# A change to a kernel

A Trainium2 kernel in raw Bass. Each change is traced through the code before it is run; then its result is given, and at the end why.

## The inputs

From the reference program:

~~~python
kernel_name = 'mk_rec_standalone_d1_rec_r8_054f4d'
~~~

The reference program's inputs, by name, type and shape:

~~~text
r_sequence_ids: int32 [1024, 200]
r_retrieved_indices: int32 [1024, 50]
L0_rec_item_embeddings: float32 [12500, 512]
L0_rec_W_rec: float32 [512, 512]
L0_rec_b_rec: float32 [512]
L0_rec_gate_W: float32 [512, 1024]
L0_rec_gate_b: float32 [512]
L0_rec_proj_W: float32 [12500, 512]
L0_rec_proj_b: float32 [12500]
~~~

## The kernel

This version passes the check below.

~~~python
from contextlib import ExitStack
import concourse.bass as bass
from concourse import mybir
ACT = mybir.ActivationFunctionType
ALU = mybir.AluOpType
AX = mybir.AxisListType
F32 = mybir.dt.float32
F32R = mybir.dt.float32r
F16 = mybir.dt.float16
BF16 = mybir.dt.bfloat16
I32 = mybir.dt.int32
P = 128
BATCH, SEQ, TOPK, ITEMS, HID = 1024, 200, 50, 12500, 512
KT = HID // P
HI = -(-ITEMS // P)
SEQ_B = SEQ - P
ROWS_B = SEQ_B + TOPK
COLS_B = 2 * HI
VALID = P
CHUNK = 256
CHUNKS = BATCH // CHUNK
BT = CHUNK // P
G = 8
GROUPS = CHUNK // G
QUAD = G // 2
E_UNITS = HI // 2
E_LOOPS, E_REST = divmod(E_UNITS, 4)
NCOL = 500
NBLK = ITEMS // NCOL
W_UNITS = 2 * NBLK
PAIRS = NBLK // 2
EARLY = GROUPS - 2 * PAIRS
assert E_REST == 1 and NBLK == 2 * PAIRS + 1 and HI % 2 == 0 and ROWS_B <= P
RAW = 4
E_PER = [sum((u + 2) % RAW == s for u in range(E_UNITS)) for s in range(RAW)]
W_PER = [sum(w % RAW == s for w in range(W_UNITS)) for s in range(RAW)]
EVEN, ODD = PAIRS + 1, PAIRS
def e_loads(c, slot, i):
    return (E_PER[slot] + W_PER[slot]) * c + i + 1
def w_loads(c, slot, i):
    return (E_PER[slot] + W_PER[slot]) * c + E_PER[slot] + i + 1
EXPONENT, LEAST, RAISED, INVERSE = 255 << 23, 15 << 23, 14 << 23, 254 << 23
STEPS = 3 * KT + 1 + 2 + 6
def build(nc, ids_a, ids_b, emb, w_rec, b_rec, w_gate, b_gate, w_proj, b_proj, out):
    out_v = out.rearrange("(c b p) n -> c p b n", b=BT, p=P)
    with ExitStack() as ctx:
        def sb(name, shape, dt):
            return ctx.enter_context(nc.sbuf_tensor(name, shape, dt))
        def sem(name):
            return ctx.enter_context(nc.semaphore(name))
        counts = sb("counts", [P, HI, 2 * CHUNK], BF16)
        raw = sb("raw", [P, RAW, 2 * HID], F32)
        e_high = sb("e_high", [P, 4, HID], F16)
        e_low = sb("e_low", [P, 4, HID], F16)
        w_high = sb("w_high", [P, 4, NCOL], F32R)
        w_low = sb("w_low", [P, 4, NCOL], F32R)
        onehot = sb("onehot", [P, 2, (2 * P + 3 * HI) * G], BF16)
        ramp = sb("ramp", [P, VALID + HI, G], BF16)
        stage_mem = sb("stage_mem", [P, KT * HID], F32)
        bias_mem = sb("bias_mem", [P, KT * CHUNK], F32)
        wrec_sb = sb("wrec_sb", [P, KT, HID], F32)
        wgate_user = sb("wgate_user", [P, KT, HID], F32)
        user = sb("user", [P, KT, CHUNK], F32)
        mix_high = sb("mix_high", [P, KT, CHUNK], F32R)
        mix_low = sb("mix_low", [P, KT, CHUNK], F32R)
        raw_ids = sb("raw_ids", [P, 2, CHUNK], I32)
        ids = sb("ids", [P, 5, CHUNK], BF16)
        mask = sb("mask", [P, 2, CHUNK], BF16)
        recip = sb("recip", [P, CHUNK], F32)
        ones = sb("ones", [P, P], BF16)
        brec_sb = sb("brec_sb", [P, KT], F32)
        bgate_sb = sb("bgate_sb", [P, KT], F32)
        row = sb("row", [P, 1], I32)
        is_hist = sb("is_hist", [P, 1], F32)
        wrap = sb("wrap", [P, 1], F32)
        retr_valid = sb("retr_valid", [P, 1], F32)
        abs_sums = sb("abs_sums", [P, HI], F32)
        exponent = sb("exponent", [P, 2], I32)
        unscale = sb("unscale", [P, HI], I32)
        scale = sb("scale", [P, HI], I32)
        scale_f, unscale_f = scale[:, :].bitcast(F32), unscale[:, :].bitcast(F32)
        def flat(t):
            return t[:, :, :].rearrange("p a b -> p (a b)")
        def by_tile(view):
            return view.rearrange("p (k b) -> p k b", k=KT)
        pooled = by_tile(flat(e_high).bitcast(F32))
        gate = by_tile(flat(e_low).bitcast(F32))
        stage = stage_mem[:, 0:2 * BT * NCOL].rearrange("p (s b n) -> p s b n", s=2, b=BT)
        wgate_retr = stage_mem[:, :].rearrange("p (k n) -> p k n", k=KT)
        bias = bias_mem[:, 0:2 * NCOL].rearrange("p (s n) -> p s n", s=2)
        retrieved = by_tile(bias_mem[:, :])
        abs_out = bias_mem[:, 0:HID].bitcast(BF16).rearrange("p (t n) -> p t n", t=2)
        place, item = user[:, 0:2, :], user[:, 2:4, :].bitcast(I32)
        acc = ctx.enter_context(nc.psum_tensor("acc", [P, 4, 512], F32))
        table = ctx.enter_context(nc.psum_tensor("table", [P, 2, QUAD, 256], F32))
        lengths = table[:, 0, 0, 0:CHUNK]
        def onehots(slot):
            lo = onehot[:, slot, 0:2 * P * G].rearrange("p (f v g) -> p f v g", f=2, g=G)
            hi = onehot[:, slot, 2 * P * G:].rearrange("p (f v g) -> p f v g", f=3, g=G)
            return lo, hi
        ids_loaded = sem("ids_loaded")
        small_loaded = sem("small_loaded")
        raw_loaded = [sem(f"raw_loaded{s}") for s in range(RAW)]
        gate_loaded = sem("gate_loaded")
        bias_loaded = [sem(f"bias_loaded{s}") for s in range(2)]
        stored = [sem(f"stored{s}") for s in range(2)]
        ramps_ready = sem("ramps_ready")
        dve_step = sem("dve_step")
        ids_ready = sem("ids_ready")
        lengths_ready = sem("lengths_ready")
        abs_ready = sem("abs_ready")
        scale_ready = sem("scale_ready")
        onehot_ready = sem("onehot_ready")
        table_ready = sem("table_ready")
        table_taken = sem("table_taken")
        e_high_ready = sem("e_high_ready")
        e_low_ready = sem("e_low_ready")
        e_used = sem("e_used")
        pooled_ready = sem("pooled_ready")
        retr_ready = sem("retr_ready")
        user_done = sem("user_done")
        user_ready = sem("user_ready")
        gate_done = sem("gate_done")
        gate_ready = sem("gate_ready")
        mix_ready = sem("mix_ready")
        w_high_ready = sem("w_high_ready")
        w_low_ready = sem("w_low_ready")
        w_used = sem("w_used")
        logits_taken = sem("logits_taken")
        block = ctx.enter_context(nc.Block())
        @block.sync
        def _(sp):
            def load_ids(c):
                if not isinstance(c, int) or c > 0:
                    sp.wait_ge(ids_ready, c)
                for n, src in enumerate((ids_a, ids_b)):
                    sp.dma_start(raw_ids[:, n, :], src[:, bass.ds(c * CHUNK, CHUNK)]).then_inc(ids_loaded, 16)
            def load_e(u, slot):
                sp.dma_start(raw[:, slot, :], emb[bass.ds(u, 1)].rearrange("a p n -> p (a n)"))\
                    .then_inc(raw_loaded[slot], 16)
            def load_w(w, slot):
                sp.dma_start(raw[:, slot, 0:2 * NCOL], w_proj[bass.ds(w, 1)].rearrange("a p n -> p (a n)"))\
                    .then_inc(raw_loaded[slot], 16)
            def load_bias(n, slot):
                sp.dma_start(bias[:, slot, :], b_proj[bass.ds(n, 1), :].broadcast_to([P, NCOL]))\
                    .then_inc(bias_loaded[slot], 16)
            def store(c, n, slot):
                sp.wait_ge(logits_taken, NBLK * c + n + 1)
                sp.dma_start(out_v[c, :, :, bass.ds(n * NCOL, NCOL)], stage[:, slot, :, :])\
                    .then_inc(stored[slot], 16)
            def first_embeddings(c):
                for j in range(RAW):
                    if not isinstance(c, int) or c > 0:
                        sp.wait_ge(w_low_ready, 2 * W_UNITS * (c - 1) + 2 * (W_UNITS - 3 + j))
                    load_e(j, (j + 2) % RAW)
            def other_embeddings(c):
                with sp.Fori(1, E_LOOPS) as i:
                    for j in range(RAW):
                        sp.wait_ge(e_low_ready, HI * c + 2 * (4 * i + j - 3))
                        load_e(4 * i + j, (j + 2) % RAW)
                sp.wait_ge(e_low_ready, HI * c + 2 * (E_UNITS - 4))
                load_e(E_UNITS - 1, (E_UNITS + 1) % RAW)
            def load_gate(c):
                again = not isinstance(c, int) or c > 0
                if again:
                    sp.wait_ge(gate_done, KT * c)
                sp.dma_start(wgate_user[:, 0:2, :], w_gate[:, 0:2, :]).then_inc(gate_loaded, 16)
                if again:
                    sp.wait_ge(stored[0], 16 * EVEN * c)
                sp.dma_start(wgate_user[:, 2:4, :], w_gate[:, 2:4, :]).then_inc(gate_loaded, 16)
                if again:
                    sp.wait_ge(stored[1], 16 * ODD * c)
                sp.dma_start(wgate_retr, w_gate[:, KT:2 * KT, :]).then_inc(gate_loaded, 16)
            def first_projection(c):
                for j in range(RAW):
                    sp.wait_ge(e_low_ready, HI * c + min(2 * (E_UNITS - 2 + j), HI))
                    load_w(j, j)
            def logits(c):
                def load_block(i, b):
                    for h in range(2):
                        sp.wait_ge(w_low_ready, 2 * W_UNITS * c + 2 * (4 * i + 2 * b + h - 3))
                        load_w(4 * i + 2 * b + h, 2 * b + h)
                load_block(1, 0)
                sp.wait_ge(mix_ready, KT * (c + 1))
                load_bias(0, 0)
                load_bias(1, 1)
                with sp.Fori(1, PAIRS) as i:
                    for b in range(2):
                        load_block(i + b, 1 - b)
                        store(c, 2 * i - 2 + b, b)
                        load_bias(2 * i + b, b)
                store(c, NBLK - 3, 0)
                load_bias(NBLK - 1, 0)
            def last_stores(c):
                store(c, NBLK - 2, 1)
                store(c, NBLK - 1, 0)
            def turn(c, more):
                logits(c - 1)
                first_embeddings(c)
                last_stores(c - 1)
                if more:
                    load_ids(c + 1)
                other_embeddings(c)
                load_gate(c)
                first_projection(c)
            load_ids(0)
            first_embeddings(0)
            sp.dma_start(wrec_sb[:, :, :], w_rec).then_inc(small_loaded, 16)
            sp.dma_start(brec_sb[:, :], b_rec).then_inc(small_loaded, 16)
            sp.dma_start(bgate_sb[:, :], b_gate).then_inc(small_loaded, 16)
            load_ids(1)
            other_embeddings(0)
            load_gate(0)
            first_projection(0)
            with sp.Fori(1, CHUNKS - 1) as c:
                turn(c, True)
            turn(CHUNKS - 1, False)
            logits(CHUNKS - 1)
            last_stores(CHUNKS - 1)
            sp.wait_ge(stored[0], 16 * EVEN * CHUNKS)
            sp.wait_ge(stored[1], 16 * ODD * CHUNKS)
        @block.gpsimd
        def _(pool):
            nc.gpsimd.iota(row[:, :], pattern=[[0, 1]], base=0, channel_multiplier=1).then_inc(ramps_ready, 1)
            nc.gpsimd.iota(ramp[:, :, :], pattern=[[1, VALID + HI], [0, G]], base=0, channel_multiplier=0,
                           allow_small_or_imprecise_dtypes=True).then_inc(ramps_ready, 1)
            nc.gpsimd.memset(ones[:, :], 1.0).then_inc(ramps_ready, 1)
        @block.scalar
        def _(act):
            def abs_unit(i, j):
                slot = (j + 2) % RAW
                act.wait_ge(raw_loaded[slot], 16 * e_loads(0, slot, i + j // 4))
                for t in range(2):
                    tile = 8 * i + 2 * j + t
                    if not isinstance(tile, int) or tile >= 2:
                        act.wait_ge(abs_ready, tile - 1)
                    nc.scalar.activation(abs_out[:, t, :], raw[:, slot, t * HID:(t + 1) * HID], ACT.Abs,
                                         accum_out=abs_sums[:, bass.ds(tile, 1)]).then_inc(abs_ready, 1)
            def take_tables(c, g):
                for q in range(2):
                    act.wait_ge(table_ready, 2 * (GROUPS * c + g) + q + 1)
                    to = counts[:, :, :].rearrange("p h (w b) -> p w h b", w=2)
                    nc.scalar.activation(
                        to[:, :, :, bass.ds(g * G + q * QUAD, QUAD)],
                        table[:, q, :, 0:COLS_B].rearrange("p b (w h) -> p w h b", w=2),
                        ACT.Copy).then_inc(table_taken, 1)
            def high_e(c, i, j, wait_used):
                slot = (j + 2) % RAW
                act.wait_ge(raw_loaded[slot], 16 * e_loads(c, slot, i))
                for t in range(2):
                    tile = 8 * i + 2 * j + t
                    if wait_used or j >= 2:
                        act.wait_ge(e_used, HI * c + tile - 3)
                    nc.scalar.activation(e_high[:, (2 * j + t) % 4, :], raw[:, slot, t * HID:(t + 1) * HID],
                                         ACT.Copy, scale=scale_f[:, bass.ds(tile, 1)]).then_inc(e_high_ready, 1)
            def sums(c, first):
                def unit(i, j, wait_used=True):
                    if first:
                        abs_unit(i, j + 1)
                        act.wait_ge(scale_ready, 4 * i + j + 1)
                    high_e(c, i, j, wait_used)
                for j in range(1 if first else 0, 4):
                    unit(0, j, False)
                with act.Fori(1, E_LOOPS) as i:
                    for j in range(4):
                        unit(i, j)
                if first:
                    act.wait_ge(scale_ready, E_UNITS)
                high_e(c, E_LOOPS, 0, True)
            def high_w(c, i, b, wait_used):
                for k in range(KT):
                    slot = 2 * b + k // 2
                    if k % 2 == 0:
                        act.wait_ge(raw_loaded[slot], 16 * w_loads(c, slot, i))
                    if wait_used:
                        act.wait_ge(w_used, 2 * W_UNITS * c + 8 * i + 4 * b + k - 3)
                    nc.scalar.activation(w_high[:, k, :], raw[:, slot, k % 2 * NCOL:(k % 2 + 1) * NCOL],
                                         ACT.Copy).then_inc(w_high_ready, 1)
            def mix(c, tables):
                act.wait_ge(e_used, HI * (c + 1))
                for k in range(KT):
                    act.wait_ge(pooled_ready, KT * c + k + 1)
                    nc.scalar.activation(retrieved[:, k, :], acc[:, k, CHUNK:2 * CHUNK], ACT.Copy,
                                         scale=1.0 / TOPK).then_inc(retr_ready, 1)
                if tables:
                    take_tables(c + 1, 0)
                act.wait_ge(small_loaded, 48)
                for o in range(KT):
                    act.wait_ge(user_done, KT * c + o + 1)
                    nc.scalar.activation(user[:, o, :], acc[:, o, 0:CHUNK], ACT.Identity,
                                         bias=brec_sb[:, o:o + 1]).then_inc(user_ready, 1)
                if tables:
                    take_tables(c + 1, 1)
                high_w(c, 0, 0, False)
                for o in range(KT):
                    act.wait_ge(gate_done, KT * c + o + 1)
                    nc.scalar.activation(gate[:, o, :], acc[:, o, 0:CHUNK], ACT.Sigmoid,
                                         bias=bgate_sb[:, o:o + 1]).then_inc(gate_ready, 1)
                    if tables:
                        take_tables(c + 1, o + 2)
                if tables:
                    take_tables(c + 1, 6)
            def logits(c, tables):
                def block_of(i, b):
                    high_w(c, i, b, True)
                    if tables:
                        take_tables(c + 1, 2 * i + b + EARLY - 1)
                high_w(c, 0, 1, True)
                if tables:
                    take_tables(c + 1, EARLY - 1)
                    take_tables(c + 1, EARLY)
                with act.Fori(1, PAIRS) as i:
                    block_of(i, 0)
                    block_of(i, 1)
                high_w(c, PAIRS, 0, True)
                if tables:
                    take_tables(c + 1, GROUPS - 1)
            def turn(c):
                mix(c - 1, True)
                logits(c - 1, True)
                act.wait_ge(mix_ready, KT * c)
                sums(c, False)
            abs_unit(0, 0)
            abs_unit(0, 1)
            with act.Fori(0, GROUPS // 2 - 1) as i:
                take_tables(0, 2 * i)
                take_tables(0, 2 * i + 1)
            act.wait_ge(scale_ready, 1)
            high_e(0, 0, 0, False)
            take_tables(0, GROUPS - 2)
            take_tables(0, GROUPS - 1)
            sums(0, True)
            with act.Fori(1, CHUNKS - 1) as c:
                turn(c)
            turn(CHUNKS - 1)
            mix(CHUNKS - 1, False)
            logits(CHUNKS - 1, False)
        @block.vector
        def _(dve):
            base, taken = [0], [0]
            def then(ins):
                taken[0] += 1
                ins.then_inc(dve_step, 1)
                dve.wait_ge(dve_step, base[0] + taken[0])
            def clamp_ids(c):
                dve.wait_ge(ids_loaded, 32 * (c + 1))
                then(nc.vector.tensor_scalar(place[:, 1, :], raw_ids[:, 1, :], 0.0, wrap[:, :], ALU.is_lt, ALU.mult))
                nc.vector.tensor_scalar(place[:, 0, :], raw_ids[:, 0, :], -1.0, None, ALU.add)
                then(nc.vector.scalar_tensor_tensor(place[:, 1, :], raw_ids[:, 1, :], is_hist[:, :],
                                                    place[:, 1, :], ALU.subtract, ALU.add))
                then(nc.vector.tensor_scalar(item, place, 0.0, float(ITEMS - 1), ALU.max, ALU.min))
                nc.vector.tensor_scalar(mask[:, 0, :], raw_ids[:, 0, :], 0.0, None, ALU.not_equal)
                then(nc.vector.tensor_scalar(mask[:, 1, :], raw_ids[:, 1, :], 0.0, is_hist[:, :],
                                             ALU.not_equal, ALU.mult))
            def split_items(c):
                hi_part, lo_part = place.bitcast(I32), item
                then(nc.vector.tensor_scalar(hi_part, item, 7, None, ALU.logical_shift_right))
                then(nc.vector.tensor_scalar(lo_part, item, P - 1, None, ALU.bitwise_and))
                nc.vector.tensor_copy(ids[:, 0:2, :], lo_part)
                nc.vector.scalar_tensor_tensor(ids[:, 2:4, :], mask[:, :, :], float(VALID), hi_part,
                                               ALU.mult, ALU.add)
                nc.vector.tensor_scalar(ids[:, 4, :], hi_part[:, 1, :], retr_valid[:, :], None, ALU.add)\
                    .then_inc(ids_ready, 1)
                dve.wait_ge(ids_ready, c + 1)
            def make_onehots(c, g, slot, parts=(0, 1), free=True):
                if free and 0 in parts:
                    dve.wait_ge(table_ready, 2 * (GROUPS * c + g) - 2)
                for n in parts:
                    view = onehots(slot)[n]
                    values = (ramp[:, 0:P, :], ramp[:, VALID:VALID + HI, :])[n]
                    at = ids[:, (0, 2)[n]:(2, 5)[n], bass.ds(g * G, G)]
                    ins = nc.vector.tensor_tensor(view, values.unsqueeze(1).broadcast_to(list(view.shape)),
                                                  at.unsqueeze(2).broadcast_to(list(view.shape)), ALU.is_equal)
                    if n == 1:
                        ins.then_inc(onehot_ready, 1)
            def find_scales(i, j):
                two = bass.ds(8 * i + 2 * j, 2)
                dve.wait_ge(abs_ready, 8 * i + 2 * j + 2)
                then(nc.vector.tensor_scalar(exponent[:, :], abs_sums[:, two].bitcast(I32), EXPONENT, None,
                                             ALU.bitwise_and))
                then(nc.vector.tensor_scalar(unscale[:, two], exponent[:, :], float(LEAST), float(-RAISED),
                                             ALU.max, ALU.add))
                nc.vector.tensor_scalar(scale[:, two], unscale[:, two], -1.0, float(INVERSE), ALU.mult, ALU.add)\
                    .then_inc(scale_ready, 1)
            def low_e(c, i, j):
                slot = (j + 2) % RAW
                for t in range(2):
                    s = (2 * j + t) % 4
                    tile = bass.ds(8 * i + 2 * j + t, 1)
                    nc.vector.tensor_scalar(counts[:, tile, :], counts[:, tile, :], unscale_f[:, tile], None, ALU.mult)
                    dve.wait_ge(e_high_ready, HI * c + 8 * i + 2 * j + t + 1)
                    nc.vector.scalar_tensor_tensor(e_low[:, s, :], raw[:, slot, t * HID:(t + 1) * HID],
                                                   scale_f[:, tile], e_high[:, s, :], ALU.mult, ALU.subtract)\
                        .then_inc(e_low_ready, 1)
            def begin_sums(c, first):
                dve.wait_ge(table_taken, 2 * GROUPS * (c + 1))
                for j in range(2):
                    if first:
                        find_scales(0, j + 1)
                    low_e(c, 0, j)
            def sums(c, more, first):
                def a_round(i, js=range(4)):
                    for j in js:
                        if first:
                            find_scales(i, j + 1)
                        low_e(c, i, j)
                a_round(0, (2, 3))
                dve.wait_ge(lengths_ready, c + 1)
                then(nc.vector.tensor_scalar(recip[:, :], lengths, 1.0, None, ALU.max))
                then(nc.vector.reciprocal(recip[:, :], recip[:, :]))
                if more:
                    a_round(1)
                    clamp_ids(c + 1)
                    a_round(2)
                    split_items(c + 1)
                    a_round(3)
                    make_onehots(c + 1, 0, 0)
                    a_round(4)
                    make_onehots(c + 1, 1, 1)
                steps, done, begin = 8 if first else 0, base[0] + taken[0], 5 if more else 1
                with dve.Fori(begin, E_LOOPS) as i:
                    if first:
                        base[0], taken[0] = done + steps * (i - begin), 0
                    a_round(i)
                if first:
                    base[0], taken[0] = done + steps * (E_LOOPS - begin), 0
                low_e(c, E_LOOPS, 0)
            def low_w(c, i, b, ks):
                for k in ks:
                    dve.wait_ge(w_high_ready, 2 * W_UNITS * c + 8 * i + 4 * b + k + 1)
                    nc.vector.tensor_tensor(w_low[:, k, :], raw[:, 2 * b + k // 2, k % 2 * NCOL:(k % 2 + 1) * NCOL],
                                            w_high[:, k, :].bitcast(F32), ALU.subtract).then_inc(w_low_ready, 1)
            def mix(c, tables):
                dve.wait_ge(e_used, HI * (c + 1))
                for k in range(KT):
                    nc.vector.tensor_tensor(pooled[:, k, :], acc[:, k, 0:CHUNK], recip[:, :], ALU.mult)\
                        .then_inc(pooled_ready, 1)
                if tables:
                    make_onehots(c + 1, 2, 0)
                dve.wait_ge(user_ready, KT * (c + 1))
                then(nc.vector.tensor_tensor(pooled, user[:, :, :], retrieved, ALU.subtract))
                if tables:
                    make_onehots(c + 1, 3, 1)
                low_w(c, 0, 0, range(KT))
                for o in range(KT):
                    dve.wait_ge(gate_ready, KT * c + o + 1)
                    then(nc.vector.tensor_tensor(pooled[:, o, :], pooled[:, o, :], gate[:, o, :], ALU.mult))
                    then(nc.vector.tensor_tensor(pooled[:, o, :], pooled[:, o, :], retrieved[:, o, :], ALU.add))
                    then(nc.vector.tensor_copy(mix_high[:, o, :], pooled[:, o, :]))
                    nc.vector.tensor_tensor(mix_low[:, o, :], pooled[:, o, :], mix_high[:, o, :].bitcast(F32),
                                            ALU.subtract).then_inc(mix_ready, 1)
                    if tables:
                        make_onehots(c + 1, o + 4, o % 2)
            def take_logits(c, i, b, wait_stored=True):
                dve.wait_ge(w_used, 2 * W_UNITS * c + 4 * (2 * i + b + 1))
                dve.wait_ge(bias_loaded[b], 16 * ((EVEN, ODD)[b] * c + i + 1))
                if wait_stored:
                    dve.wait_ge(stored[b], 16 * ((EVEN, ODD)[b] * c + i))
                nc.vector.tensor_tensor(stage[:, b, :, :], acc[:, 2 * b:2 * b + 2, 0:NCOL],
                                        bias[:, b, :].unsqueeze(1).broadcast_to([P, BT, NCOL]), ALU.add)\
                    .then_inc(logits_taken, 1)
            def logits(c, tables, after):
                def block_of(i, b):
                    for half in range(2):
                        low_w(c, i, b, (2 * half, 2 * half + 1))
                        if tables:
                            make_onehots(c + 1, 2 * i + b + EARLY, b, (half,))
                low_w(c, 0, 1, (0, 1))
                if tables:
                    make_onehots(c + 1, EARLY, 0)
                low_w(c, 0, 1, (2, 3))
                if tables:
                    make_onehots(c + 1, EARLY + 1, 1)
                take_logits(c, 0, 0, False)
                block_of(1, 0)
                take_logits(c, 0, 1, False)
                block_of(1, 1)
                take_logits(c, 1, 0)
                with dve.Fori(2, PAIRS) as i:
                    block_of(i, 0)
                    take_logits(c, i - 1, 1)
                    block_of(i, 1)
                    take_logits(c, i, 0)
                low_w(c, PAIRS, 0, range(KT))
                take_logits(c, PAIRS - 1, 1)
                after()
                take_logits(c, PAIRS, 0)
            def turn(c, more):
                mix(c - 1, True)
                logits(c - 1, True, lambda: begin_sums(c, False))
                sums(c, more, False)
            dve.wait_ge(ramps_ready, 1)
            then(nc.vector.tensor_scalar(is_hist[:, :], row[:, :], float(SEQ_B), None, ALU.is_lt))
            then(nc.vector.tensor_scalar(wrap[:, :], is_hist[:, :], float(-ITEMS), float(ITEMS), ALU.mult, ALU.add))
            then(nc.vector.tensor_scalar(retr_valid[:, :], is_hist[:, :], float(-VALID), float(VALID),
                                         ALU.mult, ALU.add))
            clamp_ids(0)
            split_items(0)
            dve.wait_ge(ramps_ready, 3)
            make_onehots(0, 0, 0, free=False)
            make_onehots(0, 1, 1, free=False)
            find_scales(0, 0)
            with dve.Fori(1, GROUPS // 2) as i:
                for j in range(2):
                    make_onehots(0, 2 * i + j, j)
            begin_sums(0, True)
            sums(0, True, True)
            start = base[0] + taken[0]
            with dve.Fori(1, CHUNKS - 1) as c:
                base[0], taken[0] = start + STEPS * (c - 1), 0
                turn(c, True)
                assert taken[0] == STEPS
            base[0], taken[0] = start + STEPS * (CHUNKS - 2), 0
            turn(CHUNKS - 1, False)
            mix(CHUNKS - 1, False)
            logits(CHUNKS - 1, False, lambda: None)
        @block.tensor
        def _(pe):
            def tables(c, g, slot, wait_taken=True):
                lo, hi = onehots(slot)
                hi_of_b = hi[:, 1:3, :, :].rearrange("p f v g -> p (f v) g")
                pe.wait_ge(onehot_ready, GROUPS * c + g + 1)
                for q in range(2):
                    if wait_taken:
                        pe.wait_ge(table_taken, 2 * (GROUPS * c + g) + q - 1)
                    for j in range(QUAD):
                        u = q * QUAD + j
                        nc.tensor.matmul(table[:, q, j, 0:COLS_B], lo[0:ROWS_B, 1, :, u],
                                         hi_of_b[0:ROWS_B, :, u],
                                         start=True, stop=False)
                        last = nc.tensor.matmul(table[:, q, j, 0:HI], lo[:, 0, :, u], hi[:, 0, :, u],
                                                start=False, stop=True)
                    last.then_inc(table_ready, 1)
            def sum_tile(c, i, j, first=False, final=False):
                tile = 8 * i + j
                pe.wait_ge(e_low_ready, HI * c + tile + 1)
                for k in (2, 3, 0, 1):
                    if first and k == 0 and (not isinstance(c, int) or c > 0):
                        pe.wait_ge(logits_taken, NBLK * c)
                    for part in (e_high, e_low):
                        last = nc.tensor.matmul(
                            acc[:, k, :], part[:, j % 4, k * P:(k + 1) * P],
                            counts[:, bass.ds(tile, 1), :].rearrange("p a b -> p (a b)"),
                            start=first and part is e_high, stop=final and part is e_low)
                last.then_inc(e_used, 1)
            def sums(c):
                pe.wait_ge(table_taken, 2 * GROUPS * (c + 1))
                pe.wait_ge(ids_ready, c + 1)
                nc.tensor.matmul(lengths, ones[:, :], mask[:, 0, :], start=True, stop=False)
                nc.tensor.matmul(lengths, ones[:, :], mask[:, 1, :], start=False, stop=True)\
                    .then_inc(lengths_ready, 1)
                if not isinstance(c, int) or c > 0:
                    pe.wait_ge(logits_taken, NBLK * c - 1)
                for j in range(8):
                    sum_tile(c, 0, j, first=j == 0)
                with pe.Fori(1, E_LOOPS) as i:
                    for j in range(8):
                        sum_tile(c, i, j)
                sum_tile(c, E_LOOPS, 0)
                sum_tile(c, E_LOOPS, 1, final=True)
            def mix(c, with_tables):
                if with_tables:
                    tables(c + 1, 0, 0)
                pe.wait_ge(small_loaded, 48)
                pe.wait_ge(pooled_ready, KT * (c + 1))
                for o in range(KT):
                    pe.wait_ge(retr_ready, KT * c + o + 1)
                    for k in range(KT):
                        last = nc.tensor.matmul(acc[:, o, 0:CHUNK], wrec_sb[:, k, o * P:(o + 1) * P],
                                                pooled[:, k, :], start=k == 0, stop=k == KT - 1)
                    last.then_inc(user_done, 1)
                if with_tables:
                    tables(c + 1, 1, 1)
                pe.wait_ge(gate_loaded, 48 * (c + 1))
                pe.wait_ge(user_ready, KT * (c + 1))
                for o in range(KT):
                    for k in range(2 * KT):
                        weights, rhs = (wgate_retr, retrieved) if k < KT else (wgate_user, user)
                        last = nc.tensor.matmul(acc[:, o, 0:CHUNK], weights[:, k % KT, o * P:(o + 1) * P],
                                                rhs[:, k % KT, :], start=k == 0, stop=k == 2 * KT - 1)
                    last.then_inc(gate_done, 1)
                    if with_tables:
                        tables(c + 1, o + 2, o % 2)
                if with_tables:
                    tables(c + 1, KT + 2, KT % 2)
            def logits_block(c, i, b, wait_taken):
                if wait_taken:
                    pe.wait_ge(logits_taken, NBLK * c + 2 * i + b - 1)
                for k in range(KT):
                    pe.wait_ge(w_low_ready, 2 * W_UNITS * c + 8 * i + 4 * b + k + 1)
                    for t in range(BT):
                        to = acc[:, 2 * b + t, 0:NCOL]
                        high, low = (m[:, k, t * P:(t + 1) * P] for m in (mix_high, mix_low))
                        nc.tensor.matmul(to, high, w_high[:, k, :], start=k == 0, stop=False)
                        nc.tensor.matmul(to, high, w_low[:, k, :], start=False, stop=False)
                        last = nc.tensor.matmul(to, low, w_high[:, k, :], start=False, stop=k == KT - 1)
                    last.then_inc(w_used, 1)
            def logits(c, with_tables):
                pe.wait_ge(mix_ready, KT * (c + 1))
                def pair(i, first):
                    for b in range(2):
                        logits_block(c, i, b, not first)
                        if with_tables and first and b == 0:
                            tables(c + 1, EARLY - 1, 1)
                        if with_tables:
                            tables(c + 1, 2 * i + b + EARLY, b)
                pair(0, True)
                with pe.Fori(1, PAIRS) as i:
                    pair(i, False)
                logits_block(c, PAIRS, 0, True)
            def turn(c):
                mix(c - 1, True)
                logits(c - 1, True)
                sums(c)
            pe.wait_ge(ramps_ready, 3)
            tables(0, 0, 0, False)
            tables(0, 1, 1)
            with pe.Fori(1, GROUPS // 2) as i:
                tables(0, 2 * i, 0)
                tables(0, 2 * i + 1, 1)
            sums(0)
            with pe.Fori(1, CHUNKS - 1) as c:
                turn(c)
            turn(CHUNKS - 1)
            mix(CHUNKS - 1, False)
            logits(CHUNKS - 1, False)
def kernel(**inputs):
    import numpy as np
    import concourse.bacc as bacc
    from concourse.bass_utils import run_bass_kernel_spmd
    x = {k: np.asarray(v) for k, v in inputs.items()}
    seq, retr = x["r_sequence_ids"], x["r_retrieved_indices"]
    ids_a = np.ascontiguousarray(seq[:, :P].T)
    ids_b = np.zeros((P, BATCH), seq.dtype)
    ids_b[:SEQ_B] = seq[:, P:].T
    ids_b[SEQ_B:ROWS_B] = retr.T
    emb = x["L0_rec_item_embeddings"]
    emb_p = np.zeros((HI * P, HID), emb.dtype)
    emb_p[:ITEMS] = emb
    emb_p = np.ascontiguousarray(emb_p.reshape(E_UNITS, 2, P, HID).transpose(0, 2, 1, 3)).reshape(E_UNITS, P, 2 * HID)
    w_rec = np.ascontiguousarray(x["L0_rec_W_rec"].T.reshape(KT, P, HID).transpose(1, 0, 2))
    w_gate = np.ascontiguousarray(x["L0_rec_gate_W"].T.reshape(2 * KT, P, HID).transpose(1, 0, 2))
    w_proj = x["L0_rec_proj_W"].T.reshape(2, 2, P, NBLK, NCOL).transpose(3, 0, 2, 1, 4)
    w_proj = np.ascontiguousarray(w_proj).reshape(W_UNITS, P, 2 * NCOL)
    arrays = {
        "ids_a": ids_a, "ids_b": ids_b, "emb": emb_p, "w_rec": w_rec,
        "b_rec": np.ascontiguousarray(x["L0_rec_b_rec"].reshape(KT, P).T), "w_gate": w_gate,
        "b_gate": np.ascontiguousarray(x["L0_rec_gate_b"].reshape(KT, P).T), "w_proj": w_proj,
        "b_proj": np.ascontiguousarray(x["L0_rec_proj_b"].reshape(NBLK, NCOL)),
    }
    nc = bacc.Bacc("TRN2", target_bir_lowering=False, num_devices=1)
    args = [nc.dram_tensor(n, a.shape, mybir.dt.from_np(a.dtype), kind="ExternalInput").ap() for n, a in arrays.items()]
    out = nc.dram_tensor("logits", (BATCH, ITEMS), F32, kind="ExternalOutput").ap()
    build(nc, *args, out)
    r = run_bass_kernel_spmd(nc, [arrays], core_ids=[0])
    return r.results[0]["logits"]
~~~

## The check

Each version is built for the chip and then run in the instruction-level simulator with its race detector on. The run must end, and the outputs must be finite and agree with the reference within bounds. A version can fail by a data race, a semaphore race, a deadlock, NaN or inf, wrong values, a read of memory that it has not written, or a refusal by the build. The simulator fills memory that was never written with NaN and refuses most reads of bytes that still belong to an earlier tile.

## Change 1, to the kernel above

~~~diff
--- before.py
+++ after.py
@@ -75,6 +75,7 @@
         wrap = sb("wrap", [P, 1], F32)
         retr_valid = sb("retr_valid", [P, 1], F32)
         abs_sums = sb("abs_sums", [P, HI], F32)
+        sigmoid_out = sb("sigmoid_out", [P, 1], F32)
         exponent = sb("exponent", [P, 2], I32)
         unscale = sb("unscale", [P, HI], I32)
         scale = sb("scale", [P, HI], I32)
@@ -320,6 +321,8 @@
                 logits(c - 1, True)
                 act.wait_ge(mix_ready, KT * c)
                 sums(c, False)
+            act.wait_ge(ramps_ready, 3)
+            nc.scalar.activation(sigmoid_out[:, :], ones[:, 0:1], ACT.Sigmoid)
             abs_unit(0, 0)
             abs_unit(0, 1)
             with act.Fori(0, GROUPS // 2 - 1) as i:
@@ -562,19 +565,27 @@
                 if with_tables:
                     tables(c + 1, 0, 0)
                 pe.wait_ge(small_loaded, 48)
-                pe.wait_ge(pooled_ready, KT * (c + 1))
+                def to_user(o, k):
+                    return nc.tensor.matmul(acc[:, o, 0:CHUNK], wrec_sb[:, k, o * P:(o + 1) * P],
+                                            pooled[:, k, :], start=k == 0, stop=k == KT - 1)
+                for k in range(2):
+                    pe.wait_ge(pooled_ready, KT * c + k + 1)
+                    for o in range(KT):
+                        if k == 0:
+                            pe.wait_ge(retr_ready, KT * c + o + 1)
+                        to_user(o, k)
                 for o in range(KT):
-                    pe.wait_ge(retr_ready, KT * c + o + 1)
-                    for k in range(KT):
-                        last = nc.tensor.matmul(acc[:, o, 0:CHUNK], wrec_sb[:, k, o * P:(o + 1) * P],
-                                                pooled[:, k, :], start=k == 0, stop=k == KT - 1)
+                    for k in range(2, KT):
+                        last = to_user(o, k)
                     last.then_inc(user_done, 1)
                 if with_tables:
                     tables(c + 1, 1, 1)
                 pe.wait_ge(gate_loaded, 48 * (c + 1))
-                pe.wait_ge(user_ready, KT * (c + 1))
                 for o in range(KT):
+                    pe.wait_ge(user_ready, KT * c + o + 1)
                     for k in range(2 * KT):
+                        if o == 0 and k == KT:
+                            pe.wait_ge(user_ready, KT * (c + 1))
                         weights, rhs = (wgate_retr, retrieved) if k < KT else (wgate_user, user)
                         last = nc.tensor.matmul(acc[:, o, 0:CHUNK], weights[:, k % KT, o * P:(o + 1) * P],
                                                 rhs[:, k % KT, :], start=k == 0, stop=k == 2 * KT - 1)
@@ -587,6 +598,8 @@
                 if wait_taken:
                     pe.wait_ge(logits_taken, NBLK * c + 2 * i + b - 1)
                 for k in range(KT):
+                    if not wait_taken:
+                        pe.wait_ge(mix_ready, KT * c + max(k + 1, BT * (b + 1)))
                     pe.wait_ge(w_low_ready, 2 * W_UNITS * c + 8 * i + 4 * b + k + 1)
                     for t in range(BT):
                         to = acc[:, 2 * b + t, 0:NCOL]
@@ -596,7 +609,6 @@
                         last = nc.tensor.matmul(to, low, w_high[:, k, :], start=False, stop=k == KT - 1)
                     last.then_inc(w_used, 1)
             def logits(c, with_tables):
-                pe.wait_ge(mix_ready, KT * (c + 1))
                 def pair(i, first):
                     for b in range(2):
                         logits_block(c, i, b, not first)
~~~

### Trace

1. The diff, hunk by hunk.
   - SBUF: new `sigmoid_out`, [P, 1] F32.
   - ACT stream start: `act.wait_ge(ramps_ready, 3)`, then a Sigmoid from `ones[:, 0:1]` into `sigmoid_out`.
   - PE `mix`, user product: loop order changed. k = 0, 1 run over all o first, then k = 2, 3 per o. It touches `acc` banks 0-3, `pooled`, `pooled_ready`, `retr_ready` and `user_done`.
   - PE `mix`, gate product: the full `user_ready` wait becomes one per o, plus a full wait at o = 0, k = KT.
   - PE `logits_block`: new `mix_ready` waits per k when `wait_taken` is false.
   - PE `logits`: the leading `mix_ready` wait is removed.

2. SBUF space, since the kernel is large. HI = 98.
   - `counts` 100352, `raw` 16384, `e_high` and `e_low` 8192, `w_high` and `w_low` 16000: 140928.
   - `onehot` 2·550·8·2 = 17600, `ramp` 226·8·2 = 3616: 162144.
   - `stage_mem` 8192, `bias_mem` 4096, `wrec_sb` 8192, `wgate_user` 8192, `user` 4096: 194912.
   - `mix_high` and `mix_low` 8192, `raw_ids` 2048, `ids` 2560, `mask` 1024, `recip` 1024, `ones` 256: 210016.
   - Two biases 32, four [P, 1] tensors 16, `abs_sums` 392, `exponent` 8, `unscale` and `scale` 784: 211248.
   
   The Trainium skill's page on SBUF gives about 208 KiB usable, 212992 bytes. Four more bytes make 211252. Even with every small tensor rounded to 32 bytes the sum is near 211520, so about 1.4 KiB remain.

3. The early Sigmoid: who writes `ones`? Pool does, in its third instruction, `nc.gpsimd.memset(ones[:, :], 1.0).then_inc(ramps_ready, 1)`. The total of `ramps_ready` is 3, so value 3 needs all three completions. Only column 0 is read, as bf16, and the output is fp32 in SBUF, legal for ScalarE. Nothing reads `sigmoid_out`. Omitting a bias also occurs in the Abs call, which is not a Copy. Could the wait hang? Pool's block has no waits, so no.

4. User product, c = 0. Previously all four `pooled_ready` were awaited first; now only `pooled_ready >= 1`. Can PE write bank 1 while DVE still reads `acc[:, 1, 0:CHUNK]` for `pooled[1]`? Before (o=1, k=0) PE waits `retr_ready >= 2`. ACT's second retrieval follows `act.wait_ge(pooled_ready, KT * c + k + 1)` with value 2, and that increment sits on the DVE read of bank 1. Thus both the DVE read and the ACT read of bank 1 are finished. For o = 0, `retr_ready >= 1` implies `pooled_ready >= 1`; for o = 3, value 4 implies 4. DVE or ACT may read bank 3 while PE writes bank 0, but these are separate banks. The same offsets hold for c = 2 (9 to 12) and c = 3 (13 to 16).

5. Data read in that product. k = 0 reads `pooled[0]` after value 1. k = 1 waits for value 2. k = 2 and 3 have no `pooled_ready` wait of their own: is `pooled[3]` written? PE already passed `retr_ready >= 4` at (o=3, k=0), which follows `pooled_ready >= 4`. The chain closes it.

6. Four accumulation groups are now open together. `acc` is [P, 4, 512] F32, so each o has one 2 KiB bank. Per the Trainium skill's page on PSUM, a `first_mm` clears bits only in its own bank and quadrants. `start` at (o, 0) clears bank o, and then k = 1, 2, 3 accumulate there. No second start falls in bank o before its stop. The order of k within each bank is still 0, 1, 2, 3, so the sums match.

7. `user_done`: `last` is rebound for k = 2, 3, so the increment sits on the k = 3 matmul of each o. Four increments per chunk, as ACT expects. ACT then reads bank o while PE works on bank o+1. Does PE requiring `retr_ready` 4 before the first `user_done` make a cycle? ACT completes all four retrievals before `take_tables(c + 1, 0)` and before any `user_done` wait, so there is none.

8. Gate product. At o = 0 PE waits `user_ready >= KT*c+1` and overwrites bank 0. ACT's Identity read of bank 0 carries exactly that increment. k = 0..3 use `wgate_retr` and `retrieved`; `gate_loaded` is waited for above, and `retrieved` is complete from step 5. At k = 4 the wait for `KT*(c+1)` precedes any read of `user`. For o = 1..3 all four are already in. DVE's overwrite of `pooled` waits for `user_ready` full, which follows all `user_done`, hence all PE reads of it.

9. Logits start. Values of `KT*c + max(k+1, BT*(b+1))` with BT = 2: for b = 0, k = 0..3 the offsets are 2, 2, 3, 4; for b = 1 always 4. Block b = 0 writes banks 0 and 1. Might ACT still be reading a gate there? `mix_ready` offset 2 follows DVE's `gate_ready` offset 2, incremented by the Sigmoid reads of banks 0 and 1. Banks 2 and 3 may still be read by ACT, but are not written until b = 1 with offset 4. The stationary tiles `mix_high[:, k]` and `mix_low[:, k]` need offset k+1, and each wait is at least that; the increment is on `mix_low`, and `mix_high` was awaited through `then` before it.

10. Side effects of earlier `w_used`. ACT's `high_w(c, 0, 1, True)` waits offset k+1 and overwrites `w_high[k]`. The increment is on the last matmul of that k. DVE's `w_low[k]` rewrite waits for that `w_high_ready`, so it follows too. SP's `load_bias` over `retrieved` has its own full `mix_ready` wait. `stage`, over `wgate_retr`, is written by DVE only after its `w_used` wait.

11. Later trips: pair i = 1..11 and block 12 have no `mix_ready` wait, but PE passed offset 4 at i = 0, k = 3. They keep their `logits_taken` waits. Deadlock at i = 0: to reach `mix_ready` 4, DVE's onehot builds at o = 2 need tables through group 4, and PE issued groups up to 6 in `mix`. DVE's `low_w(c, 0, 0)` precedes the gate loop. Each new wait demands no more than the removed one at the same stream position.

12. Weighing: no fault emerged. The riskiest new access is PE's start matmul into `acc[:, o, 0:CHUNK]` while DVE is still working through `pooled`. It is closed by `pe.wait_ge(retr_ready, KT * c + o + 1)` through ACT's `pooled_ready` wait. The forecast is that the version runs to the end with the same values.

Verdict before the run: it passes the check (chance of passing: 94 in 100).

### Result

The version passed the check.

## Why change 1 passed

A near version failed with a data race:

~~~text
PsumBankConflict: PSUM bank conflict (core 0): PE WRITE(acc) and the earlier Activation READ(acc) both use PSUM bank 1, partitions 0-31, and nothing orders them: the earlier instruction is Activation instruction #1097 and engine PE is only synchronized with Activation instructions through #1096.
Prior Instruction I-1875 : ACT Activation wait:S[gate_done]>=14 out=[dt.float32@e_low_set+256:[[1024, 128], [1, 256]]] in=[dt.float32@acc_set+512:[[2048, 128], [1, 256]], dt.float32@bgate_sb_set+1:[[4, 128], [1, 1]], 1, 0] func=ActivationFunctionType.Sigmoid  update:S[gate_ready]++1
[cut]
~~~

From that version to this one:

~~~diff
--- before.py
+++ after.py
@@ -600,5 +600,5 @@
                 for k in range(KT):
                     if not wait_taken:
-                        pe.wait_ge(mix_ready, KT * c + k + 1)
+                        pe.wait_ge(mix_ready, KT * c + max(k + 1, BT * (b + 1)))
                     pe.wait_ge(w_low_ready, 2 * W_UNITS * c + 8 * i + 4 * b + k + 1)
                     for t in range(BT):
~~~

The tightest point is the start of `logits_block(c, 0, 0, False)`. Its k = 0 matmuls write `acc[:, 2 * b + t, 0:NCOL]` for t = 0 and 1, so banks 0 and 1, once `mix_ready` allows it. ACT still reads those banks one at a time in the gate Sigmoids.

The near version waited `KT * c + k + 1`, offset 1 at k = 0, which proves only that Sigmoid o = 0 has ended. Its message names an ACT Sigmoid with `gate_done>=14` reading `acc_set+512`: c = 3, o = 1, bank 1, unordered against PE's write.

`max(k + 1, BT * (b + 1))` makes the offset 2. DVE raises `mix_ready` for o = 1 only after `gate_ready` offset 2, which rides on that Sigmoid. For b = 1 the offset is 4, covering banks 2 and 3.

In the first three chunks `tables(c + 1, KT + 2, KT % 2)` likely hid the hazard: its `table_taken` wait reaches group 5, taken after Sigmoid o = 3. The last chunk has no tables. The kernel before the change waited for `KT * (c + 1)` in `logits`.

The rule is in the message and in the Trainium skill's PSUM page: two engines' accesses to one bank and quadrant must be ordered, whatever their columns.

On a chip. No chip run of this version is shown, and a pass in the simulator leaves that open.

The trace in hindsight. The forecast was right. Step 9 decided it: offsets 2, 2, 3, 4 for b = 0 and 4 for b = 1, each tied to the Sigmoid reads.

Step 11 is false in "Each new wait demands no more than the removed one at the same stream position". The moved `retr_ready` wait now demands offset 4 before the first `user_done`, where offset 1 sufficed, and the ACT wait on `ramps_ready` replaces nothing. Steps 7 and 3 close both.

Step 12 names the user product as "the riskiest new access"; the near run points to the banks 0 and 1 write at the logits start.

The pass settles the doubt on space in step 2 and on deadlock in steps 7 and 11, for the check only. No step rests on left-out lines.

To carry over. When a full wait before a matmul loop is split per k, check the first trip against every PSUM bank it writes as well as the operand tiles it reads, and check the last chunk, where interleaved work that ordered the engines is absent.
